# A change to a kernel

A Trainium2 kernel in raw Bass. Each change is traced through the code before it is run; then its result is given, and at the end why.

## The inputs

From the reference program:

~~~python
kernel_name = 'mk_gps_d1_gnn_r8_5834b6'
~~~

The reference program's inputs, by name, type and shape:

~~~text
x: float32 [6250, 256]
src: int32 [106250]
dst: int32 [106250]
L0_gnn_ln_w: float32 [256]
L0_gnn_ln_b: float32 [256]
L0_gnn_W1: float32 [256, 512]
L0_gnn_att_src1: float32 [8, 64]
L0_gnn_att_dst1: float32 [8, 64]
L0_gnn_b1: float32 [512]
L0_gnn_W2: float32 [512, 256]
L0_gnn_att_src2: float32 [1, 256]
L0_gnn_att_dst2: float32 [1, 256]
L0_gnn_b2: float32 [256]
L0_mix_t: float32 [4]
L0_mix_w_qkv: float32 [256, 384]
L0_mix_mem_kv: float32 [2, 4, 32, 4]
L0_mix_w_out: float32 [128, 256]
L0_mix_b_out: float32 [256]
L0_mix_g_out: float32 [256]
L0_mix_g_pre: float32 [256]
L0_ffn_gate_w: float32 [256, 8]
L0_ffn_gate_b: float32 [8]
L0_ffn_w1: float32 [8, 256, 1024]
L0_ffn_b1: float32 [8, 1024]
L0_ffn_w2: float32 [8, 1024, 256]
L0_ffn_b2: float32 [8, 256]
~~~

## The kernel

This version passes the check below. Parts that the changes do not touch are left out, as marked.

~~~python
from contextlib import ExitStack
import math
import concourse.bass as bass
from concourse import mybir
F32 = mybir.dt.float32
I32 = mybir.dt.int32
BF16 = mybir.dt.bfloat16
ALU = mybir.AluOpType
ACT = mybir.ActivationFunctionType
X = mybir.AxisListType.X
RMAX = bass.bass_isa.ReduceOp.max
IndexOn = bass.IndirectOffsetOnAxis
P = 128
N, D = 6250, 256
TILES = -(-N // P)
# ... lines 16 to 22 left out
SLOTS = 2 * GROUPS + CROSS
KT = 4
PG = GROUPS // KT
VPB = CROSS // KT
# ... lines 27 to 37 left out
EPS = 1e-5
# ... lines 39 to 43 left out
EXPERTS, FF = 8, 1024
CAP = -(-5 * N // (4 * EXPERTS))
CT = -(-CAP // P)
ROWX = 2 * D + 4
AT_W, AT_ID, AT_R, AT_NM = 2 * D, 2 * D + 1, 2 * D + 2, 2 * D + 3
REC = ROWX - D
NOBODY = float(1 << 20)
# ... lines 51 to 108 left out
        self.eng, self.sem, self.base, self.n = eng, sem, 0, 0
    def at(self, base):
        self.base, self.n = base, 0
    def link(self, ins):
        self.n += 1
        ins.then_inc(self.sem, 1)
        self.eng.wait_ge(self.sem, self.base + self.n)
# ... lines 116 to 126 left out
def one(ap, axis, n):
    shape = list(ap.shape)
    shape.insert(axis, n)
    return ap.unsqueeze(axis).to_broadcast(shape)
def gps_program(nc, x, src, dst, ln_w, ln_b, W1, att_s1, att_d1, b1, W2, att_s2, att_d2, b2,
# ... lines 132 to 134 left out
    with root:
# ... lines 136 to 139 left out
        xbuf = dram("xbuf", [EXPERTS * CT * P, REC])
# ... lines 141 to 148 left out
            def sb(name, shape, dt=F32):
                return stack.enter_context(nc.sbuf_tensor(name, shape, dt))
            def sem(name):
                taken.append(nc.alloc_semaphore(name=name))
                return taken[-1]
            return sb, sem
        sb, sem = allocator(root)
        PS = root.enter_context(nc.psum_tensor("PS", [P, 8, 512], F32))
# ... lines 157 to 162 left out
        SRC = sb("SRC", [P, SLOTS + VPB], I32)
        DST = sb("DST", [P, SLOTS + VPB])
        TK = sb("TK", [1, STEPS], I32)
        AD2 = sb("AD2", [P, TILES, 2])
        unit = sb("unit", [P, TILES])
        dev = locals()
        with ExitStack() as mid:
# ... lines 170 to 176 left out
            ACC = sb1("ACC1", [P, TILES, ROW1])
            dev.update(W2A=W2A, b1c=b1c, b1m=b1m, AD1=AD1)
            front(nc, allocator, dev, ACC)
            walk(nc, allocator, dev, LAYER1, table1, AD1, ADM, SELF, ACC)
            between(nc, allocator, dev, ACC, AD2)
# ... lines 182 to 186 left out
        dev.update(c1=c1, c2=c2, w1=w1, w2=w2)
        with ExitStack() as tokens:
            sbt, _ = allocator(tokens)
            XR = sbt("XR", [P, TILES, ROWX])
            GW, gb = sbt("GW", [P, 2, EXPERTS]), sbt("gb", [P, EXPERTS])
            gate_in = sem("gate_in")
            dev.update(GW=GW, gb=gb, gate_in=gate_in)
            with ExitStack() as mid:
# ... lines 195 to 197 left out
                ACC = sb2("ACC2", [P, TILES, D + 1])
                walk2(nc, allocator, dev, table2, AD2, ADM, SELF, ACC, XR, weights[:, :])
                weights_in = [sem(f"weights_in{u}") for u in range(2)]
                first_in = [sem(f"e_first_in{i}") for i in range(4)]
                flat, size = XR[:, :, :].rearrange("p t n -> p (t n)"), 2 * CT * REC
                XB = flat[:, 0:size].rearrange("p (u j n) -> p u j n", u=2, j=CT)
                XN = flat[:, size:size + 2 * CT * D].rearrange("p (u j n) -> p u j n", u=2, j=CT)
                deliver(nc, allocator, dev, ACC, XR, weights_in, XB, first_in)
# ... lines 206 to 209 left out
def front(nc, allocator, dev, ACC):
    PS, ident, iota_row, ones, mean, rstd, unit, SRC, DST, TK, AD1 = (dev[k] for k in (
        "PS", "ident", "iota_row", "ones", "mean", "rstd", "unit", "SRC", "DST", "TK", "AD1"))
# ... lines 213 to 216 left out
    with ExitStack() as st:
        sb, sem = allocator(st)
        xt = ACC[:, :, :].rearrange("p t c -> p (t c)")[:, TILES * (ROW1 - D):].rearrange("p (t d) -> p t d", d=D)
        Y = sb("Y", [P, 4, D])
# ... lines 221 to 225 left out
        bn = sb("bn", [P, TILES, 6])
        va, ta, nmr = (sb(n, [P, TILES]) for n in ("va", "ta", "nmr"))
# ... lines 228 to 246 left out
        to_root, rooted, scaled, wa_ready = sem("to_root"), sem("rooted"), sem("scaled"), sem("wa_ready")
# ... lines 248 to 258 left out
        def _(sp):
# ... lines 260 to 265 left out
            with nc.allow_non_contiguous_dma(reason="one destination per group"):
# ... lines 267 to 275 left out
            with nc.allow_non_contiguous_dma(reason="a bias per partition"):
# ... lines 277 to 279 left out
            for t in range(TILES):
                sp.wait_ge(rows_ready, t + 1)
                sp.dma_start(table1[t * P:(t + 1) * P, :], ACC[:, t, :]).then_inc(rows_stored, 16)
# ... lines 283 to 315 left out
        def _(act):
# ... lines 317 to 323 left out
            def root(p):
                act.wait_ge(to_root, p + 1)
                act.activation(ta[:, FROM[p]:FROM[p + 1]], ta[:, FROM[p]:FROM[p + 1]], ACT.Sqrt).then_inc(rooted, 1)
            def normal(t):
# ... lines 328 to 330 left out
                act.activation(Y[:, t % 4, :], xt[:, t, :], ACT.Identity, bias=nmr[:, t:t + 1], scale=rstd[:, t:t + 1]).then_inc(y_ready, 1)
            def copy(t):
# ... lines 333 to 335 left out
                for k in range(2):
                    last = act.activation(YT[:, t % 4, k, :], PS[:, 4 + t % 2, k * P:(k + 1) * P], ACT.Identity, bias=lb[:, k:k + 1], scale=lw[:, k:k + 1])
# ... lines 338 to 347 left out
            for t in range(FROM[1], TILES):
# ... lines 349 to 351 left out
                if t in (7, 16, 26):
                    root((7, 16, 26).index(t) + 2)
                if t == 31:
                    act.wait_ge(to_root, len(PIECES) + 1)
                    act.activation(tu[:, :], tu[:, :], ACT.Sqrt).then_inc(rooted, 1)
# ... lines 357 to 412 left out
        def _(dve):
            own_, fold_, edge_ = Chain(dve, own), Chain(dve, fold_own), Chain(dve, edge_own)
            def statistics(p, some):
                a, b = FROM[p], FROM[p + 1]
                if some[0] == a:
                    dve.wait_ge(x_in[p], 32 if b == TILES else 16)
                for t in some:
                    last = dve.bn_stats(bn[:, t, :], xt[:, t, :])
                if some[-1] == b - 1:
                    own_.link(last)
            def spread(p):
                a, b = FROM[p], FROM[p + 1]
                me, mo, ve, vo = (bn[:, a:b, c] for c in (1, 4, 2, 5))
                own_.link(dve.tensor_tensor(ta[:, a:b], me, mo, ALU.subtract))
                own_.link(dve.scalar_tensor_tensor(ta[:, a:b], ta[:, a:b], 0.25, ta[:, a:b], ALU.mult, ALU.mult))
                own_.link(dve.tensor_tensor(va[:, a:b], ve, vo, ALU.add))
                own_.link(dve.scalar_tensor_tensor(va[:, a:b], va[:, a:b], 1.0 / D, ta[:, a:b], ALU.mult, ALU.add))
                dve.tensor_scalar(ta[:, a:b], va[:, a:b], EPS, None, ALU.add).then_inc(to_root, 1)
                own_.link(dve.tensor_tensor(mean[:, a:b], me, mo, ALU.add))
                own_.link(dve.tensor_scalar(mean[:, a:b], mean[:, a:b], 0.5, None, ALU.mult))
            def scales(p):
                a, b = FROM[p], FROM[p + 1]
                dve.wait_ge(rooted, p + 1)
                own_.link(dve.reciprocal(rstd[:, a:b], ta[:, a:b]))
# ... lines 437 to 452 left out
            def rows(t):
                u = t % 2
                dve.wait_ge(tile_done, t + 1)
                dve.tensor_copy(ACC[:, t, :].rearrange("p (a b) -> p a b", a=2), PS[:, 2 * u:2 * u + 2, 0:HALF])
# ... lines 457 to 465 left out
            def crossings():
                dve.wait_ge(tiles_spread, 1)
                edge_.link(dve.tensor_scalar(junk[:, :], PS[0:CROSS, 6:8, :].rearrange("p a b -> p (a b)")[:, 0:2 * GROUPS], lane[:, :], None,
                                             ALU.is_le, ALU.add, accum_out=slot_f[:, :]))
# ... lines 470 to 475 left out
                edge_.link(dve.tensor_scalar(first_v[:, :], tile_v[:, :], float(P), None, ALU.mult))
            def edges_to_float(k):
                if k == 0:
# ... lines 479 to 481 left out
                    edge_.link(dve.tensor_scalar(first_f[:, :], first_f[:, :], float(P), None, ALU.mult))
                edge_.link(dve.tensor_copy(SF[:, k, :], SE[:, k, :]))
                edge_.link(dve.tensor_copy(DF[:, k, :], DE[:, k, :]))
                edge_.link(dve.tensor_scalar(DF[:, k, :], DF[:, k, :], first_f[:, k:k + 1], None, ALU.subtract))
                dve.tensor_copy(D16[:, k, :], DF[:, k, :]).then_inc(rows_narrow, 1)
                if k == KT - 1:
# ... lines 488 to 490 left out
                    edge_.link(dve.tensor_scalar(DFV[:, :], DFV[:, :], first_v[:, :], None, ALU.subtract))
                    dve.tensor_copy(DV16[:, :], DFV[:, :]).then_inc(rows_narrow, 1)
                    dve.engine_nop().then_inc(edges_float, 1)
            def edge_rows(k):
# ... lines 495 to 500 left out
                dve.tensor_copy(halves(DST[:, part]), ps[:, 1, :, :, :]).then_inc(edge_copied, 1)
            def across_rows():
# ... lines 503 to 506 left out
                dve.tensor_copy(by_block(DST[:, 0:SLOTS])[:, :, 4 * SEAT:HALF_SLOTS], by_block(PS[:, 6, CROSS:2 * CROSS]))
# ... lines 508 to 515 left out
            def unit_first():
                own_.link(dve.tensor_tensor(tv[:, :], rstd[:, :], rstd[:, :], ALU.mult))
                own_.link(dve.tensor_tensor(tv[:, :], tv[:, :], va[:, :], ALU.mult))
                dve.tensor_scalar(tu[:, :], tv[:, :], float(D), None, ALU.mult).then_inc(to_root, 1)
            def unit_last():
                dve.wait_ge(rooted, len(PIECES) + 1)
# ... lines 522 to 529 left out
            def some(t, first, per, p):
                a = FROM[p] + per * (t - first)
                if first <= t and a < FROM[p + 1]:
                    statistics(p, range(a, min(a + per, FROM[p + 1])))
            statistics(0, range(0, FROM[1]))
            spread(0)
            attention(0, lambda: scales(0))
            attention(1)
            statistics(1, range(FROM[1], FROM[2]))
            for t in range(TILES):
                rows(t)
                if t == 0:
                    spread(1)
# ... lines 543 to 549 left out
                if t in (4, 13, 23):
                    spread((4, 13, 23).index(t) + 2)
                if t in (6, 15, 25):
                    scales((6, 15, 25).index(t) + 2)
# ... lines 554 to 587 left out
def walk(nc, allocator, dev, layer, table, AD, ADM, SELF, ACC, arena=None):
    PS, ident, iota_row, ones, SRC, DST, TK = (dev[k] for k in (
        "PS", "ident", "iota_row", "ones", "SRC", "DST", "TK"))
# ... lines 591 to 598 left out
    with ExitStack() as st:
        sb, sem = allocator(st)
# ... lines 601 to 614 left out
        spread = sem(tag + "spread")
# ... lines 616 to 627 left out
        xspread = sb("x" + tag + "spread", [P, H])
# ... lines 629 to 684 left out
        def _(act):
# ... lines 686 to 693 left out
            def scale_last(n, r):
                if H == 8:
                    act.wait_ge(weighed, n + 1)
                    for h in range(H):
                        at, w = h // 4 * HALF + h % 4 * C1, h // 4 * HALF + 4 * C1 + h % 4
                        feat = G[:, r, B - 1, at:at + C1]
                        last = act.activation(feat, feat, ACT.Copy, scale=G[:, r, B - 1, w:w + 1])
                    last.then_inc(act_scaled, 1)
            def scale_own(t):
                for h in range(H):
                    at = h // 4 * HALF + h % 4 * C1
                    last = act.activation(ACC[:, t, at:at + C1], ACC[:, t, at:at + C1], ACT.Copy, scale=SELF[:, t, h:h + 1])
# ... lines 706 to 715 left out
            act.activation(ACC[:, :, :].rearrange("p t (a c) -> p (t a) c", a=2)[:, :, 4 * C1:],
# ... lines 717 to 737 left out
        def _(pe):
            def spread_nodes(n):
# ... lines 740 to 748 left out
                last.then_inc(spread, 1)
# ... lines 750 to 784 left out
        def _(dve):
            def one_hot(n, half):
                two = slice(2 * half, 2 * half + 2)
                last = dve.tensor_tensor(S[:, n % RING, two, :], one(iota_row[:, :], 1, 2), one(DST[:, n * B + 2 * half:n * B + 2 * half + 2], 2, P), ALU.is_equal)
# ... lines 789 to 795 left out
            def logits(n, between=lambda b: None):
                r = n % RING
                dve.wait_ge(spread, n + 1)
# ... lines 799 to 812 left out
                dve.scalar_tensor_tensor(z, z, shift[:, 0:1], node[:, r % 2, :, H:2 * H], ALU.subtract, ALU.subtract).then_inc(z_ready, 1)
                between(3)
            def scale(n, b):
# ... lines 816 to 823 left out
                last = dve.tensor_tensor(feat, feat, one(weight, 3, C1), ALU.mult)
                if b > 0:
                    last.then_inc(scaled, 1)
            def merge(t, at, k, _, slots):
                dve.wait_ge(summed, k + 1)
                acc = ACC[:, bass.ds(t, 1), :].rearrange("p t (a c) -> p (t a) c", a=2)
                dve.tensor_tensor(acc, acc, PS[:, 2 * at:2 * at + 2, 0:HALF], ALU.add).then_inc(merged, 1)
            def scale_own(a, b):
                for t in range(a, b):
                    feat = ACC[:, t, :].rearrange("p (a c) -> p a c", a=2)[:, :, 0:4 * C1].rearrange("p a (h c) -> p a h c", h=4)
                    weight = SELF[:, t, :].rearrange("p (a h) -> p a h", a=2)
                    dve.tensor_tensor(feat, feat, one(weight, 3, C1), ALU.mult).then_inc(own_scaled, 1)
            left = []
            def step(n, hots=True, more=True):
                mine = list(zip(tiles_of(mybir.EngineType.DVE, n), seats_of(n, 3), steps_of(n)))
                scale(n + 1, 0)
                scale(n + 1, 1)
# ... lines 841 to 844 left out
                scale(n + 1, 2)
# ... lines 846 to 871 left out
            dve.tensor_tensor(XZ[:, :, :], one(exta[:, 0:H], 1, TILES), AD[:, :, H:2 * H], ALU.add).then_inc(bound_own, 1)
            dve.tensor_tensor(S[:, 0:4, :, :].rearrange("p r b q -> p (r b) q"), one(iota_row[:, :], 1, 4 * B),
                              one(DST[:, 0:4 * B], 2, P), ALU.is_equal).then_inc(hot, 4)
            dve.wait_ge(flag_ready, 1)
            with dve.If(dve.value_load(wide[0:1, 0:1], min_val=0, max_val=1) > 0):
# ... lines 877 to 881 left out
                def largest(k, slots):
                    t = dve.value_load(TK[0:1, bass.ds(k, 1)], min_val=0, max_val=TILES - 1)
                    xown_.at(1 + slots[0] * per)
                    for s in slots:
                        dve.wait_ge(xfetched, 16 * s + 16)
                        xown_.link(dve.tensor_scalar(XS[:, :], iota_row[:, :], DST[:, bass.ds(s, 1)], None, ALU.is_equal))
                        xown_.link(dve.tensor_scalar(off[:, :], XS[:, :], 1.0, BIG, ALU.subtract, ALU.mult))
# ... lines 889 to 915 left out
            dve.tensor_tensor(XZ[:, :, :], MX[:, :, :], ADM[:, :, H:2 * H], ALU.subtract).then_inc(xz_ready, 1)
            dve.wait_ge(shift_ready, 1)
            split_.link(dve.tensor_scalar(ADM[:, :, H:2 * H], ADM[:, :, H:2 * H], shift[:, 0:1], None, ALU.subtract))
            split_.link(dve.tensor_copy(parts[:, :, 0, :], ADM[:, :, :]))
            split_.link(dve.tensor_tensor(rest[:, :, :], ADM[:, :, :], parts[:, :, 0, :], ALU.subtract))
            split_.link(dve.tensor_copy(parts[:, :, 1, :], rest[:, :, :]))
            split_.link(dve.tensor_tensor(rest[:, :, :], rest[:, :, :], parts[:, :, 1, :], ALU.subtract))
# ... lines 923 to 929 left out
            for b in range(B - 1):
                scale(0, b)
# ... lines 932 to 954 left out
def walk2(nc, allocator, dev, table, AD, ADM, SELF, ACC, XR, rings):
    PS, ident, iota_row, ones, SRC, DST, TK = (dev[k] for k in (
        "PS", "ident", "iota_row", "ones", "SRC", "DST", "TK"))
# ... lines 958 to 967 left out
    with ExitStack() as st:
        sb, sem = allocator(st)
# ... lines 970 to 983 left out
        st_ready, spread, z_ready, weighed, scaled, summed, merged, own, split, parts_ready = (
            sem("w1_" + n) for n in ("st_ready", "spread", "z_ready", "weighed", "scaled", "summed", "merged",
                                     "logit_own", "split", "parts_ready"))
        early = carver(XR[:, :, :].rearrange("p t n -> p (t n)"))
# ... lines 988 to 1021 left out
        r1, nmr, nmu, ss = (sb(n, [P, TILES]) for n in ("mix_r1", "mix_nmr", "mix_nmu", "mix_ss"))
# ... lines 1023 to 1043 left out
        def raw(t):
            return XR[:, bass.ds(t, 1), 0:D].rearrange("p a b -> p (a b)")
        def skip(t):
            return XR[:, bass.ds(t, 1), D:2 * D].rearrange("p a b -> p (a b)")
        @block.sync
        def _(sp):
# ... lines 1050 to 1072 left out
            def clear(e):
# ... lines 1074 to 1076 left out
                sp.dma_start(rows, one(blank[:, :], 1, CT)).then_inc(cleared, 16)
            def raw_rows(c):
                if c == 0:
                    sp.wait_ge(cleared, 16 * EXPERTS)
                    sp.wait_ge(cw_ready, 1)
                a, b = 7 * c, min(7 * c + 7, TILES - 1)
                sp.dma_start(XR[:, a:b, 0:D], x[a * P:b * P, :].rearrange("(t p) n -> p t n", p=P)).then_inc(xc_in[c], 16)
                if c == 6:
                    sp.dma_start(XR[0:LAST, TILES - 1, 0:D], x[(TILES - 1) * P:N, :]).then_inc(xc_in[6], 16)
# ... lines 1086 to 1091 left out
            for n in range(NB):
# ... lines 1093 to 1105 left out
                if 64 <= n < 64 + 2 * EXPERTS and n % 2 == 0:
# ... lines 1107 to 1129 left out
        def _(act):
# ... lines 1131 to 1133 left out
            def keys(a):
                def normal(t):
                    if t.among(TILES):
# ... lines 1137 to 1142 left out
                        act.activation(YA[:, t.slot(2), :], XA[:, t.slot(6), :], ACT.Identity, bias=column(nmu, t.n), scale=column(unit, t.n)).then_inc(a_y, 1)
# ... lines 1144 to 1158 left out
            def context(a):
                def exps(g):
                    if g.among(PAIRS):
# ... lines 1162 to 1167 left out
                        act.activation(KX[:, g.slot(2), 0:w], KE[:, bass.ds(g.n * 2 * P, w)], ACT.Exp, bias=nkm[:, :],
                                       accum_out=kg[:, bass.ds(g.n, 1)]).then_inc(b_exp, 1)
# ... lines 1170 to 1178 left out
            def queries(a, phase):
                def normal(t):
                    if t.among(TILES):
# ... lines 1182 to 1187 left out
                        act.activation(YC[:, :], raw(t.n), ACT.Identity, bias=column(nmu, t.n), scale=column(unit, t.n)).then_inc(c_y, 1)
# ... lines 1189 to 1194 left out
                def exps(t):
                    if t.among(TILES):
                        act.wait_ge(c_max, t.n + 1)
                        s = t.slot(2)
                        for h in range(MH):
                            last = act.activation(q[:, s, h * MD:(h + 1) * MD], PS[:, 3, h * MD:(h + 1) * MD], ACT.Exp,
                                                  bias=nqm[:, s, h:h + 1], accum_out=qs[:, s, h:h + 1])
# ... lines 1202 to 1208 left out
                def keep(t):
                    if t.among(TILES):
                        act.wait_ge(c_o, t.n + 1)
                        act.activation(skip(t.n), PS[:, 3, 2 * P:2 * P + D], ACT.Copy)
                        act.activation(PS[:, 3, 2 * P:2 * P + D], PS[:, 3, 2 * P:2 * P + D], ACT.Square, accum_out=column(ss, t.n)).then_inc(c_ot, 1)
                def root(t):
                    if t.base % 6 == 0 and t.among(TILES):
# ... lines 1216 to 1218 left out
                        act.activation(ss[:, bass.ds(t.n, w)], ss[:, bass.ds(t.n, w)], ACT.Sqrt).then_inc(c_root, 1)
# ... lines 1220 to 1227 left out
            for at in range(HALFWAY, TILES, 4):
                some = range(at, min(at + 4, TILES))
                act.activation(ACC[:, some[0]:some[-1] + 1, :], ones[:, 0:1].unsqueeze(1).to_broadcast([P, len(some), W]),
                               ACT.Copy, scale=0.0).then_inc(zeroed, 1)
# ... lines 1232 to 1256 left out
        def _(pe):
            def spread_nodes(b_, t=None):
# ... lines 1259 to 1267 left out
                last.then_inc(spread, 1)
# ... lines 1269 to 1410 left out
        def _(dve):
            mix_ = Chain(dve, mix_own)
            def turned_hot(b_):
                u, v = divmod(b_.slot(2 * CHUNK), CHUNK)
                dve.wait_ge(row_in[u], b_.round(2 * CHUNK) * 16 + 16)
                if not b_.fixed or b_.base > 2:
                    dve.wait_ge(spread, b_.n - 2)
                dve.tensor_scalar(ST[:, b_.slot(3), :, :].rearrange("p b e -> p (b e)"), DR[:, u, v, :], lanes[:, 0:1], None, ALU.is_equal).then_inc(st_ready, 1)
            def logits(n, r, rounds, between=lambda b: None):
                dve.wait_ge(spread, n + 1)
# ... lines 1421 to 1431 left out
                dve.tensor_tensor(z, z, node[:, r % 2, :, 1:2], ALU.subtract).then_inc(own, 1)
# ... lines 1433 to 1435 left out
            def scale(n, r, j):
                dve.wait_ge(weighed, n + 1)
                for b in (2 * j, 2 * j + 1):
                    last = dve.tensor_scalar(SW[:, r % 2, b, :], iota_row[:, :], DST[:, bass.ds(n * B + b, 1)],
                                             PW[:, r, b, :], ALU.is_equal, ALU.mult)
                last.then_inc(scaled, 1)
            def merge(at, k, _, slots):
# ... lines 1443 to 1445 left out
                acc = ACC[:, bass.ds(t, 1), :].rearrange("p t c -> p (t c)")
                dve.tensor_tensor(acc, acc, PS[:, SUMS[at], 0:W], ALU.add).then_inc(merged, 1)
            def step(b, more=True):
                n, r = b.n, b.slot(RING)
                scale(n + 1, (r + 1) % RING, 0)
                if not b.fixed or n > 0:
                    merge(seats_of(b.back(1), len(SUMS))[-1], *steps_of(b.back(1))[-1])
                scale(n + 1, (r + 1) % RING, 1)
# ... lines 1454 to 1458 left out
            def prepare(m):
# ... lines 1460 to 1464 left out
                if m == 1:
                    dve.tensor_scalar(r1[:, :], rstd[:, :], 1.0, None, ALU.add)
# ... lines 1467 to 1469 left out
                if m == 2:
                    dve.tensor_scalar(go[:, :], go[:, :], 16.0, None, ALU.mult)
                    dve.tensor_scalar(bo[:, :], bo[:, :], 1.0 / MH, None, ALU.mult)
                    dve.memset(XR[:, TILES - 1, 0:D], 0.0)
# ... lines 1474 to 1477 left out
            def add_mine(t, b):
                if t.among(TILES):
# ... lines 1480 to 1483 left out
                    acc = ACC[:, bass.ds(t.n, 1), :].rearrange("p t c -> p (t c)")
# ... lines 1485 to 1510 left out
            def queries(a, phase):
# ... lines 1512 to 1516 left out
                def share(t):
                    if t.among(TILES):
# ... lines 1519 to 1523 left out
                        dve.tensor_tensor(qv, qv, one(qs[:, s, :], 2, MD), ALU.mult).then_inc(c_qn, 1)
# ... lines 1525 to 1533 left out
                def finish(t):
                    if t.among(TILES):
# ... lines 1536 to 1538 left out
                        finish_.link(dve.scalar_tensor_tensor(o, raw(t.n), column(r1, t.n), o, ALU.mult, ALU.add))
# ... lines 1540 to 1555 left out
            dve.memset(ACC[:, 0:HALFWAY, :], 0.0).then_inc(zeroed, 1)
# ... lines 1557 to 1562 left out
            bound_.link(dve.tensor_copy(MX[:, :, :], one(exta[:, 0:1], 1, TILES)))
# ... lines 1564 to 1567 left out
            with dve.If(dve.value_load(wide[0:1, 0:1], min_val=0, max_val=1) > 0):
# ... lines 1569 to 1571 left out
                def largest(k, slots):
                    t = dve.value_load(TK[0:1, bass.ds(k, 1)], min_val=0, max_val=TILES - 1)
                    xown_.at(1 + slots[0] * 5)
                    for s in slots:
                        dve.wait_ge(xfetched, 16 * s + 16)
                        xown_.link(dve.tensor_scalar(XS[:, :], iota_row[:, :], DST[:, bass.ds(s, 1)], None, ALU.is_equal))
                        xown_.link(dve.tensor_scalar(off[:, :], XS[:, :], 1.0, BIG, ALU.subtract, ALU.mult))
# ... lines 1579 to 1598 left out
            dve.tensor_tensor(XZ[:, :, :], XZ[:, :, :], ADM[:, :, 1:2], ALU.subtract).then_inc(xz_ready, 1)
            split_ = Chain(dve, split)
            split_.link(dve.tensor_copy(parts[:, :, 0, :], ADM[:, :, :]))
            split_.link(dve.tensor_tensor(rest[:, :, :], ADM[:, :, :], parts[:, :, 0, :], ALU.subtract))
            split_.link(dve.tensor_copy(parts[:, :, 1, :], rest[:, :, :]))
            split_.link(dve.tensor_tensor(rest[:, :, :], rest[:, :, :], parts[:, :, 1, :], ALU.subtract))
# ... lines 1605 to 1608 left out
            scale(0, 0, 0)
            scale(0, 0, 1)
# ... lines 1611 to 1626 left out
def between(nc, allocator, dev, ACC, AD2):
    PS, ident, table1, table2 = (dev[k] for k in ("PS", "ident", "table1", "table2"))
# ... lines 1629 to 1634 left out
    with ExitStack() as st:
        sb, sem = allocator(st)
        RD = sb("RD", [P, TILES, H1])
# ... lines 1638 to 1648 left out
        def by_head(t):
            return ACC[:, t, :].rearrange("p (a c) -> p a c", a=2)[:, :, 0:4 * C1].rearrange("p a (h c) -> p a h c", h=4)
        def columns(t, k):
            at = k // 2 * HALF + k % 2 * P
            return ACC[:, t, at:at + P]
# ... lines 1654 to 1661 left out
        def _(dve):
            own_ = Chain(dve, own)
            def denominators(a, b):
                sums = ACC[:, a:b, :].rearrange("p t (a c) -> p t a c", a=2)[:, :, :, 4 * C1:]
                own_.link(dve.reciprocal(RD[:, a:b, :].rearrange("p t (a h) -> p t a h", a=2), sums))
            def quotient(t):
                o4 = by_head(t)
                dve.tensor_tensor(o4, o4, one(RD[:, t, :].rearrange("p (a h) -> p a h", a=2), 3, C1), ALU.mult).then_inc(q_ready, 1)
# ... lines 1670 to 1680 left out
            def quotients(g):
                for t in members(g):
                    quotient(t)
# ... lines 1684 to 1687 left out
                    elu(g, k)
            denominators(0, FIRST[4])
            quotients(0)
            quotients(1)
            for g in range(GR):
                ahead = members(g + 2) if g + 2 < GR else ()
                def some(k):
                    if k < len(ahead):
                        quotient(ahead[k])
                curve(g, some)
                if g == 1:
                    denominators(FIRST[4], TILES)
        @block.scalar
        def _(act):
            def exps(g, k):
                i, n = FT * g + k, P * len(members(g))
                act.wait_ge(turned, i + 1)
                if i >= 4:
                    act.wait_ge(el_ready, i - 3)
                act.activation(EX[:, i % 4, 0:n], PS[:, i % BANKS, 0:n], ACT.Exp, bias=b1c[:, k:k + 1]).then_inc(ex_ready, 1)
            def rows(t):
                act.wait_ge(rows_done, t + 1)
                if t >= 4:
                    act.wait_ge(stored[t % 4], 16 * (t // 4))
                act.activation(row[:, t % 4, 0:1 + D], PS[:, BANKS + t % 2, 0:1 + D], ACT.Copy)
                act.activation(AD2[:, t, :], PS[:, BANKS + t % 2, 0:D + 2:D + 1], ACT.Copy).then_inc(rows_ready, 1)
            def store(t):
                act.wait_ge(rows_ready, t + 1)
                act.dma_start(table2[t * P:(t + 1) * P, :], row[:, t % 4, :]).then_inc(stored[t % 4], 16)
            act.wait_ge(units, 1)
            for k in range(FT):
                exps(0, k)
            for k in range(FT):
                exps(1, k)
            rows(0)
            for g in range(1, GR):
                mine = members(g)
                for k in range(FT):
                    if g + 1 < GR:
                        exps(g + 1, k)
                    if k < len(mine):
                        store(mine[k] - 1)
                        rows(mine[k])
            store(TILES - 1)
        @block.tensor
        def _(pe):
            def turn(g, k):
                i, who = FT * g + k, members(g)
                pe.wait_ge(q_ready, who[-1] + 1)
                if i >= BANKS:
                    pe.wait_ge(r_ready, i - BANKS + 1)
                for j, t in enumerate(who):
                    last = pe.transpose(PS[:, i % BANKS, j * P:(j + 1) * P], columns(t, k), ident[:, :])
                last.then_inc(turned, 1)
            def product(g, t):
                j = t - FIRST[g]
                pe.wait_ge(el_ready, FT * g + FT)
                if t > 1:
                    pe.wait_ge(rows_ready, t - 1)
                for k in range(FT):
                    last = pe.matmul(PS[:, BANKS + t % 2, 0:ROW2], ELT[:, g % 2, k, j * P:(j + 1) * P], W2A[:, k, :],
                                     start=k == 0, stop=k == FT - 1)
                last.then_inc(rows_done, 1)
            for g in range(2):
                for k in range(FT):
                    turn(g, k)
            product(0, 0)
            for g in range(1, GR):
                if g + 1 < GR:
                    turn(g + 1, 0)
                    turn(g + 1, 1)
                for j, t in enumerate(members(g)):
                    product(g, t)
                    if j < 2 and g + 1 < GR:
                        turn(g + 1, j + 2)
def load_weights(sp, dev, e, u, done):
    def at(a):
        return a[bass.ds(e, 1)]
    sp.dma_start(dev["w1"][:, u, :, :], at(dev["ew1"]).rearrange("a (k p) f -> p (a k) f", p=P)).then_inc(done, 16)
    sp.dma_start(dev["c1"][:, u, :], at(dev["eb1"]).rearrange("a (k p) -> p (a k)", p=P)).then_inc(done, 16)
# ... lines 1768 to 1774 stand in the diff
    LASTG = len(PARTS) - 1
    NOWHERE = float(1 << 20)
    assert AT[-1] == TILES
# ... lines 1778 to 1785 stand in the diff
        order = sb("order", [P, EXPERTS])
        XT = sb("XT1", [P, 4, 2, P])
        lmax, first, psum_, place, full = (sb(n, [P, TILES]) for n in ("lmax", "first", "psum_", "place", "full"))
        spare = carver(dev["SRC"][:, :].bitcast(F32))
        EXL, CU = spare("EXL", [P, TILES, EXPERTS]), spare("CU", [P, TILES, EXPERTS])
        LG = dev["DST"][:, 6 * TILES:(6 + EXPERTS) * TILES].rearrange("p (t e) -> p t e", e=EXPERTS)
        OH = sb("OH", [P, TILES, EXPERTS], BF16)
        BASE = sb("BASE", [P, len(PARTS), EXPERTS], BF16)
        MORE = sb("MORE", [P, EXPERTS])
        put = sb("put", [P, TILES], I32)
        tri = sb("tri", [P, P], BF16)
# ... lines 1797 to 1803 stand in the diff
        block = st.enter_context(nc.Block())
        @block.sync
        def _(sp):
            with nc.allow_non_contiguous_dma(reason="a bias per partition"):
                load_weights(sp, dev, 0, 0, weights_in[0])
            sp.wait_ge(written, 16 * (len(PARTS) + 1))
            for r in range(4):
                sp.wait_ge(placed[r], 16 * len(range(r, TILES, 4)))
            for i in range(4):
                sp.dma_start(XB[:, 0, 2 * i:2 * i + 2, :],
                             xbuf[2 * i * P:2 * (i + 1) * P, :].rearrange("(j p) n -> p j n", p=P)).then_inc(first_in[i], 16)
        @block.gpsimd
        def _(pool):
            pool.memset(ones16[:, :], 1.0).then_inc(consts, 1)
            pool.affine_select(out=tri[:, :], in_=ones[:, :], compare_op=ALU.is_gt, fill=0.0,
                               base=0, pattern=[[1, P]], channel_multiplier=-1).then_inc(consts, 1)
            pool.iota(lane[:, :], [[0, 1]], base=0, channel_multiplier=1, allow_small_or_imprecise_dtypes=True).then_inc(consts, 1)
            pool.iota(order[:, :], [[-1, EXPERTS]], base=EXPERTS, channel_multiplier=0, allow_small_or_imprecise_dtypes=True).then_inc(consts, 1)
            pool.iota(XR[:, :, AT_ID], [[P, TILES]], base=0, channel_multiplier=1, allow_small_or_imprecise_dtypes=True).then_inc(record, 1)
            pool.wait_ge(record, 1)
            for g in range(len(PARTS)):
                pool.wait_ge(put_ready, g + 1)
                for t in range(AT[g], AT[g + 1]):
                    pool.indirect_dma_start(xbuf, IndexOn(ap=put[:, t:t + 1], axis=0), XR[:, t, D:], None,
                                            bounds_check=EXPERTS * CAP - 1, oob_is_err=False).then_inc(placed[t % 4], 16)
            for r in range(4):
                pool.wait_ge(placed[r], 16 * len(range(r, TILES, 4)))
        @block.vector
        def _(dve):
            own_ = Chain(dve, own)
            own_.link(dve.reciprocal(RD[:, :], ACC[:, :, D]))
# ... lines 1835 to 1868 stand in the diff
                raw = PS[:, 2 + g % 2, 0:w * EXPERTS].rearrange("p (t e) -> p t e", e=EXPERTS)
                def each(column):
# ... lines 1871 to 1879 stand in the diff
                own_.link(dve.tensor_tensor(LG[:, s, :], LG[:, s, :], all_(gb[:, :]), ALU.add))
                own_.link(dve.tensor_reduce(lmax[:, s], LG[:, s, :], X, ALU.max))
                own_.link(dve.tensor_tensor(CU[:, s, :], LG[:, s, :], each(lmax[:, s]), ALU.is_equal))
                dve.tensor_tensor(EXL[:, s, :], LG[:, s, :], each(lmax[:, s]), ALU.subtract).then_inc(shifted, 1)
                own_.link(dve.tensor_tensor(CU[:, s, :], CU[:, s, :], all_(order[:, :]), ALU.mult))
                own_.link(dve.tensor_reduce(first[:, s], CU[:, s, :], X, ALU.max))
                dve.tensor_tensor(OH[:, s, :], all_(order[:, :]), each(first[:, s]), ALU.is_equal).then_inc(hot, 1)
                dve.wait_ge(hot, g + 1)
                if g < LASTG:
                    own_.link(dve.tensor_reduce(MORE[:, :], OH[:, s, :].rearrange("p t e -> p e t"), X, ALU.add))
                    own_.link(dve.tensor_tensor(BASE[:, g + 1, :], BASE[:, g, :], MORE[:, :], ALU.add))
            def assign(g):
                s, w = slice(AT[g], AT[g + 1]), PARTS[g]
                dve.wait_ge(counted, g + 1)
                own_.link(dve.tensor_tensor(CU[:, s, :], PS[:, 4 + g % 2, 0:w * EXPERTS].rearrange("p (t e) -> p t e", e=EXPERTS), OH[:, s, :], ALU.mult))
                own_.link(dve.tensor_reduce(place[:, s], CU[:, s, :], X, ALU.add))
                own_.link(dve.tensor_scalar(full[:, s], place[:, s], float(CAP), NOWHERE, ALU.is_ge, ALU.mult))
                if g == LASTG:
                    own_.link(dve.tensor_scalar(lane[:, :], lane[:, :], float(LAST), NOWHERE, ALU.is_ge, ALU.mult))
                    own_.link(dve.tensor_tensor(full[:, TILES - 1:TILES], full[:, TILES - 1:TILES], lane[:, :], ALU.add))
                own_.link(dve.scalar_tensor_tensor(place[:, s], first[:, s], -float(CAP), place[:, s], ALU.mult, ALU.add))
                dve.wait_ge(exped, g + 1)
                own_.link(dve.tensor_reduce(psum_[:, s], EXL[:, s, :], X, ALU.add))
# ... lines 1903 to 1908 stand in the diff
                    upto = min(AT[g + 1] + more, TILES)
                    sums(done, upto)
                    done = upto
                    then(g)
        @block.scalar
        def _(act):
            def copy(t):
                act.wait_ge(turned, t + 1)
# ... lines 1917 to 1926 stand in the diff
                act.activation(EXL[:, s, :], EXL[:, s, :], ACT.Exp).then_inc(exped, 1)
                if g < LASTG:
                    act.dma_start(out[a * P:b * P, :].rearrange("(t p) n -> p t n", p=P), XR[:, s, D:2 * D]).then_inc(written, 16)
# ... lines 1930 to 1937 stand in the diff
                    if g > 0 and t == AT[g] + LEAD:
                        weights(g - 1)
            weights(LASTG)
        @block.tensor
        def _(pe):
            def turn(t):
                pe.wait_ge(x1_ready, t + 1)
                if t > 1:
                    pe.wait_ge(copied, t - 1)
                for k in range(2):
                    last = pe.transpose(PS[:, t % 2, k * P:(k + 1) * P], XR[:, t, D + k * P:D + (k + 1) * P], ident[:, :])
                last.then_inc(turned, 1)
            def product(t, g):
                at = (t - AT[g]) * EXPERTS
                pe.wait_ge(copied, t + 1)
                for k in range(2):
                    last = pe.matmul(PS[:, 2 + g % 2, at:at + EXPERTS], XT[:, t % 4, k, :], GW[:, k, :], start=k == 0, stop=k == 1)
                last.then_inc(lg_done, 1)
            def count(g):
                a, b, w = AT[g], AT[g + 1], PARTS[g]
                pe.wait_ge(hot, g + 1)
                place_ = PS[:, 4 + g % 2, 0:w * EXPERTS]
                pe.matmul(place_, tri[:, :], OH[:, a:b, :].rearrange("p t e -> p (t e)"), start=True, stop=False)
                pe.matmul(place_.rearrange("p (t e) -> p t e", e=EXPERTS), ones16[:, :], one(BASE[:, g, :], 1, w), start=False, stop=False)
                for i in range(w - 1):
                    later = place_[:, (i + 1) * EXPERTS:].rearrange("p (t e) -> p t e", e=EXPERTS)
                    last = pe.matmul(later, ones16[:, :], one(OH[:, a + i, :], 1, w - 1 - i), start=False, stop=i == w - 2)
                last.then_inc(counted, 1)
            pe.wait_ge(loaded, 32)
            for k in range(2):
                last = pe.matmul(PS[:, 6, 0:EXPERTS], ones[:, :], GW[:, k, :], start=k == 0, stop=k == 1)
            last.then_inc(gate_sum, 1)
            pe.wait_ge(consts, 2)
            for g in range(len(PARTS)):
                a, b = AT[g], AT[g + 1]
                for t in range(a, b):
                    turn(t)
                    if t > 0:
                        product(t - 1, g if t > a else g - 1)
                    if g > 0 and t == a + LEAD:
                        count(g - 1)
            product(TILES - 1, LASTG)
            count(LASTG)
def experts(nc, allocator, dev, weights_in, XB, XN, first_in):
    PS, ident, xbuf, out = (dev[k] for k in ("PS", "ident", "xbuf", "out"))
    w1, w2, c1, c2 = (dev[k] for k in ("w1", "w2", "c1", "c2"))
    KF = FF // P
    CH = [(0, 512), (512, CAP - 512)]
    REST = CAP - (CT - 1) * P
    with ExitStack() as st:
        sb, sem = allocator(st)
        XT = sb("XT", [P, 2, CT * P])
        HT = sb("HT", [P, KF, CAP])
        who = sb("who", [P, 2, CT], I32)
        Y = sb("Ye", [P, 4, D])
        CW = sb("CWe", [P, 4, D])
        CL = sb("CL", [P, 2, D])
        YX = sb("YX", [P, 2, D])
        number = sb("numb", [P, 2, D], I32)
        finite = sb("fini", [P, 2, D], I32)
        O = sb("Oe", [P, 4, D])
        rows_in = [sem(f"e_rows_in{u}") for u in range(2)]
        scattered = [sem(f"e_scattered{r}") for r in range(4)]
        nobody, passed, released = sem("e_nobody"), sem("e_passed"), sem("e_released")
        turned, copied, up, relu, down, own, o_ready = (sem("e_" + n) for n in ("turned", "copied", "up", "relu", "down", "own", "o_ready"))
        y_ready, who_ready = sem("e_y_ready"), sem("e_who_ready")
        bias_ready, under = sem("e_bias_ready"), sem("e_under")
        normed, ready = sem("e_normed"), sem("e_ready")
        block = st.enter_context(nc.Block())
        PER = 4
        def rows_of(j):
            return P if j < CT - 1 else REST
        def later(e, u):
            return (e - (2 if u == 0 else 1)) * 8 + 16
        @block.sync
        def _(sp):
            def load_rows(e, u):
                sp.dma_start(XB[:, u, :, :], xbuf[bass.ds(e * CAP, CT * P), :].rearrange("(j p) n -> p j n", p=P)).then_inc(rows_in[u], 16)
            load_rows(1, 1)
            with nc.allow_non_contiguous_dma(reason="a bias per partition"):
                load_weights(sp, dev, 1, 1, weights_in[1])
            for e, u in tiles(sp, 0, EXPERTS - 2, 2):
                sp.wait_ge(o_ready, CT * e + CT)
                load_rows(e + 2, u)
                with nc.allow_non_contiguous_dma(reason="a bias per partition"):
                    load_weights(sp, dev, e + 2, u, weights_in[u])
        @block.tensor
        def _(pe):
# ... lines 2026 to 2062 left out
            for e, u in tiles(pe, 1, EXPERTS - 1, 2):
# ... lines 2064 to 2066 left out
            e = EXPERTS - 1
# ... lines 2068 to 2070 left out
        def _(act):
            def norm(u, j):
                act.activation(XN[:, u, j, :], XB[:, u, j, 0:D], ACT.Identity, bias=XB[:, u, j, AT_NM - D:AT_NM - D + 1],
                               scale=XB[:, u, j, AT_R - D:AT_R - D + 1]).then_inc(normed, 1)
            def expert(e, u, more=True):
# ... lines 2076 to 2078 left out
                for c, (at, n) in enumerate(CH):
                    for f in range(KF):
                        act.wait_ge(up, 2 * KF * e + KF * c + f + 1)
                        act.activation(HT[:, f, at:at + n], PS[:, 2 + f % 2, 0:n], ACT.Relu, bias=c1[:, u, f:f + 1]).then_inc(relu, 1)
# ... lines 2083 to 2089 left out
                for j in range(CT):
# ... lines 2091 to 2093 left out
                    act.activation(CW[0:n, r, :], c2[0:n, u, :], ACT.Copy, scale=XB[0:n, u, j, AT_W - D:AT_W - D + 1]).then_inc(bias_ready, 1)
# ... lines 2095 to 2102 left out
            for e, u in tiles(act, 1, EXPERTS - 1, 2):
                expert(e, u)
            expert(EXPERTS - 1, (EXPERTS - 1) % 2, more=False)
        @block.gpsimd
        def _(pool):
            for e, u in tiles(pool, 0, EXPERTS, 2):
# ... lines 2109 to 2114 left out
            for r in range(4):
                pool.wait_ge(scattered[r], 32 * EXPERTS)
        @block.vector
        def _(dve):
# ... lines 2119 to 2124 left out
            def finish(e, u):
# ... lines 2126 to 2136 left out
                for j in range(CT):
                    n, v, r = rows_of(j), j % 2, j % 4
                    y, c, z, x1 = Y[0:n, r, :], CL[0:n, v, :], YX[0:n, v, :], XB[0:n, u, j, 0:D]
# ... lines 2140 to 2146 left out
                    dve.tensor_tensor(z, y, x1, ALU.add)
                    own_.link(dve.tensor_tensor(c, c, x1, ALU.add))
# ... lines 2149 to 2162 left out
            for e, u in tiles(dve, 1, EXPERTS - 1, 2):
                copy(e + 1)
                finish(e, u)
            finish(EXPERTS - 1, (EXPERTS - 1) % 2)
# ... lines 2167 to 2191 left out
~~~

## The check

Each version is built for the chip and then run in the instruction-level simulator with its race detector on. The run must end, and the outputs must be finite and agree with the reference within bounds. A version can fail by a data race, a semaphore race, a deadlock, NaN or inf, wrong values, a read of memory that it has not written, or a refusal by the build. The simulator fills memory that was never written with NaN and refuses most reads of bytes that still belong to an earlier tile.

## Change 1, to the kernel above

~~~diff
--- before.py
+++ after.py
@@ -1768,7 +1768,7 @@
     sp.dma_start(dev["c2"][:, u, :], at(dev["eb2"]).rearrange("a n -> (a n)").partition_broadcast(P)).then_inc(done, 16)
     sp.dma_start(dev["w2"][:, u, :, :], at(dev["ew2"]).rearrange("a (k p) n -> p (a k) n", p=P)).then_inc(done, 16)
 PARTS = (4, 5, 8, 14, 10, 8)
-AHEAD, LEAD, ROOT = 3, 3, 2
+AHEAD, LEAD, ROOT, SQUARES = 3, 3, 2, 2
 def deliver(nc, allocator, dev, ACC, XR, weights_in, XB, first_in):
     PS, ident, ones, iota_row, xbuf, out = (dev[k] for k in ("PS", "ident", "ones", "iota_row", "xbuf", "out"))
     AT = [sum(PARTS[:g]) for g in range(len(PARTS) + 1)]
@@ -1778,8 +1778,8 @@
     with ExitStack() as st:
         sb, sem = allocator(st)
         RD = dev["rstd"]
-        bn = dev["DST"][:, 0:6 * TILES].rearrange("p (t a) -> p t a", a=6)
-        me, va, ta = (sb(n, [P, TILES]) for n in ("me1", "va1", "ta1"))
+        total, squares, ta = (sb(n, [P, TILES]) for n in ("total1", "squares1", "ta1"))
+        gone, eps = sb("gone1", [P, 3, D]), sb("eps1", [P, 1])
         r1, nm = XR[:, :, AT_R], XR[:, :, AT_NM]
         GW, gb, loaded = dev["GW"], dev["gb"], dev["gate_in"]
         gs = sb("gs", [P, EXPERTS])
@@ -1797,7 +1797,7 @@
         ones16 = sb("ones16", [P, P], BF16)
         lane = sb("lane", [P, 1])
         x1_ready, own, record = sem("r_x1_ready"), sem("r_own"), sem("r_record")
-        to_root, rooted = sem("g_to_root"), sem("g_rooted")
+        squared, rooted, eps_ready = sem("g_squared"), sem("g_rooted"), sem("g_eps")
         turned, copied, lg_done, gate_sum = sem("g_turned"), sem("g_copied"), sem("lg_done"), sem("g_gate_sum")
         shifted, exped, hot, counted, put_ready, consts = (sem("t_" + n) for n in ("shifted", "exped", "hot", "counted", "put", "consts"))
         placed, written = [sem(f"d_placed{r}") for r in range(4)], sem("d_written")
@@ -1835,34 +1835,20 @@
             def x1(t):
                 return XR[:, t, D:2 * D]
             def quotient(t):
-                dve.scalar_tensor_tensor(x1(t), ACC[:, t, 0:D], RD[:, t:t + 1], x1(t), ALU.mult, ALU.add).then_inc(x1_ready, 1)
-            def statistics(t):
-                dve.wait_ge(x1_ready, t + 1)
-                return dve.bn_stats(bn[:, t, :], x1(t))
+                dve.scalar_tensor_tensor(x1(t), ACC[:, t, 0:D], RD[:, t:t + 1], x1(t), ALU.mult, ALU.add,
+                                         accum_out=total[:, t:t + 1]).then_inc(x1_ready, 1)
             def sums(a, b):
                 for t in range(a, b):
-                    if t == 0:
-                        quotient(0)
-                    if t + 1 < TILES:
-                        quotient(t + 1)
-                    last = statistics(t)
-                    if t + 1 in AT:
-                        own_.link(last)
-                        spread(AT.index(t + 1) - 1)
-            def spread(g):
+                    quotient(t)
+            def means(g):
                 s, w = slice(AT[g], AT[g + 1]), PARTS[g]
                 if g == 0:
                     dve.wait_ge(consts, 4)
                     dve.wait_ge(loaded, 32)
                     dve.wait_ge(gate_sum, 1)
-                    own_.link(dve.tensor_scalar(gs[:, :], PS[:, 6, 0:EXPERTS], 0.5, None, ALU.mult))
-                own_.link(dve.tensor_tensor(ta[:, s], bn[:, s, 1], bn[:, s, 4], ALU.subtract))
-                own_.link(dve.scalar_tensor_tensor(ta[:, s], ta[:, s], 0.25, ta[:, s], ALU.mult, ALU.mult))
-                own_.link(dve.tensor_tensor(va[:, s], bn[:, s, 2], bn[:, s, 5], ALU.add))
-                own_.link(dve.tensor_scalar(va[:, s], va[:, s], 1.0 / D, EPS, ALU.mult, ALU.add))
-                dve.tensor_tensor(ta[:, s], ta[:, s], va[:, s], ALU.add).then_inc(to_root, 1)
-                own_.link(dve.tensor_tensor(me[:, s], bn[:, s, 1], bn[:, s, 4], ALU.add))
-                own_.link(dve.tensor_tensor(LG[:, s, :], one(me[:, s], 2, EXPERTS), one(gs[:, :], 1, w), ALU.mult))
+                    own_.link(dve.tensor_scalar(gs[:, :], PS[:, 6, 0:EXPERTS], 1.0 / D, None, ALU.mult))
+                dve.wait_ge(x1_ready, AT[g + 1])
+                own_.link(dve.tensor_tensor(LG[:, s, :], one(total[:, s], 2, EXPERTS), one(gs[:, :], 1, w), ALU.mult))
             def choose(g):
                 a, b, w = AT[g], AT[g + 1], PARTS[g]
                 s = slice(a, b)
@@ -1871,9 +1857,10 @@
                     return one(column, 2, EXPERTS)
                 def all_(row):
                     return one(row, 1, w)
+                means(g)
                 dve.wait_ge(rooted, g + 1)
                 own_.link(dve.reciprocal(r1[:, s], ta[:, s]))
-                own_.link(dve.scalar_tensor_tensor(nm[:, s], me[:, s], -0.5, r1[:, s], ALU.mult, ALU.mult))
+                own_.link(dve.scalar_tensor_tensor(nm[:, s], total[:, s], -1.0 / D, r1[:, s], ALU.mult, ALU.mult))
                 dve.wait_ge(lg_done, b)
                 own_.link(dve.tensor_tensor(LG[:, s, :], raw, LG[:, s, :], ALU.subtract))
                 own_.link(dve.tensor_tensor(LG[:, s, :], LG[:, s, :], each(r1[:, s]), ALU.mult))
@@ -1903,6 +1890,7 @@
                 own_.link(dve.reciprocal(XR[:, s, AT_W], psum_[:, s]))
                 dve.scalar_tensor_tensor(put[:, s], full[:, s], float(EXPERTS * CAP), place[:, s], ALU.add, ALU.add).then_inc(put_ready, 1)
             own_.link(dve.memset(BASE[:, 0, :], 0.0))
+            dve.memset(eps[:, :], EPS).then_inc(eps_ready, 1)
             done = 0
             for g in range(len(PARTS)):
                 for more, then in ((AHEAD, choose), (AHEAD + 2, assign)):
@@ -1917,10 +1905,18 @@
                 if t > 3:
                     act.wait_ge(lg_done, t - 3)
                 act.activation(XT[:, t % 4, :, :], PS[:, t % 2, 0:2 * P].rearrange("p (k q) -> p k q", k=2), ACT.Copy).then_inc(copied, 1)
+            def square(t):
+                if t < TILES:
+                    act.wait_ge(x1_ready, t + 1)
+                    if t >= 3:
+                        act.wait_ge(squared, t - 2)
+                    act.activation(gone[:, t % 3, :], XR[:, t, D:2 * D], ACT.Square, bias=total[:, t:t + 1], scale=-float(D),
+                                   accum_out=squares[:, t:t + 1]).then_inc(squared, 1)
             def root(g):
                 s = slice(AT[g], AT[g + 1])
-                act.wait_ge(to_root, g + 1)
-                act.activation(ta[:, s], ta[:, s], ACT.Sqrt).then_inc(rooted, 1)
+                act.wait_ge(eps_ready, 1)
+                act.wait_ge(squared, AT[g + 1])
+                act.activation(ta[:, s], squares[:, s], ACT.Sqrt, bias=eps[:, 0:1], scale=float(D) ** -3).then_inc(rooted, 1)
             def weights(g):
                 a, b, s = AT[g], AT[g + 1], slice(AT[g], AT[g + 1])
                 act.wait_ge(shifted, g + 1)
@@ -1930,8 +1926,11 @@
                 else:
                     act.dma_start(out[a * P:(b - 1) * P, :].rearrange("(t p) n -> p t n", p=P), XR[:, a:b - 1, D:2 * D]).then_inc(written, 16)
                     act.dma_start(out[(b - 1) * P:N, :], XR[0:LAST, b - 1, D:2 * D]).then_inc(written, 16)
+            for t in range(SQUARES):
+                square(t)
             for g in range(len(PARTS)):
                 for t in range(AT[g], AT[g + 1]):
+                    square(t + SQUARES)
                     copy(t)
                     if t == AT[g + 1] - ROOT:
                         root(g)
~~~

### Trace

1. The hunks in order:
   - Constants: `SQUARES = 2` joins `AHEAD, LEAD, ROOT = 3, 3, 2`.
   - Buffers: the `bn` view over DST, `me` and `va` go. `total`, `squares` [P, TILES], `gone` [P, 3, D] and `eps` [P, 1] come.
   - Semaphores: `to_root` goes. `squared` and `eps_ready` come.
   - DVE sums: `quotient` gains `accum_out=total[:, t:t+1]`. `statistics` and `spread` go. `sums(a, b)` now issues `quotient(t)` for a..b-1 only, where the old one also issued `quotient(t + 1)`.
   - DVE `means(g)`: fills `gs` from PS bank 6 and LG from `total`. It is called inside `choose`, and `nm` now reads `total`.
   - DVE start: memset of `eps`.
   - ACT: `square(t)` reads x1 and `total`, and writes `gone` and `squares`. `root(g)` reads `squares` and `eps`.
   - ACT loop: squares 0 and 1 come first, then `square(t + SQUARES)` before each `copy(t)`.

2. Arithmetic. `Square` of `-D*x + total` is D²(mean − x)². Summed over 256 columns it is D³·var. `root` scales by `float(D) ** -3`, adds `eps` as bias and takes the root: sqrt(var + EPS), as before. `nm` is −total/D·r1, the same as the old −0.5·(me+mo)·r1. The gate term was (2·mean)(0.5·sum) and is now total·(sum/D). All three agree.

3. Operands. `bias=total[:, t:t+1]` and `bias=eps[:, 0:1]` are [P, 1] SBUF pointers, and the scales are immediates. The Trainium skill's ScalarE page allows each of them, and also an accumulator output. `total[:, t]` is written by quotient t before `x1_ready` reaches t+1, and `square(t)` waits `t + 1`. `eps` is written before `eps_ready`, which root awaits. `squares` is written by the accumulator of `square`.

4. Could the ring `gone[:, t % 3, :]` be rewritten too early? `square(3)` waits `squared` at 1, so square 0 is complete; `square(48)` waits 46, which covers square 45, the former user of slot 0. The distance of three is covered.

5. Could root read a square that is not done? `root(0)` is issued at t = 4 − 2 = 2, after squares 0..4 have been issued. It waits `squared` ≥ 4. Only ACT increments this count, and the Trainium skill calls ACT's queue strict FIFO. Squares 0..3 are the first four increments.

6. Removed waits. The DVE's own wait on `x1_ready` in `statistics` is replaced in `means` by `dve.wait_ge(x1_ready, AT[g + 1])`. For g = 0 that is 4, before `total[:, 0:4]` is read. `means(0)` keeps the waits on `consts`, `loaded` and `gate_sum` before the DVE uses `order`, `gb` and bank 6. LG keeps its columns from 6·TILES on, and nothing now uses the columns of `bn`.

7. Space: `gone` adds 3·256·4 = 3072 bytes per partition and `eps` a padded few. The total cannot be formed from the printed lines, and the growth is small.

8. Progress of the pipeline. AT = 0, 4, 9, 17, 31, 41, 49. The DVE loop runs `sums(done, upto)` with `upto = min(AT[g + 1] + more, TILES)`, then `choose` (more = 3) or `assign` (more = 5). Can ACT's look-ahead of two tiles always be fed before the DVE blocks?

   First trip, g = 0, choose: upto = 7, quotients 0..6, `x1_ready` = 7. `choose(0)` needs `rooted` ≥ 1 and `lg_done` ≥ 4. ACT does squares 0 and 1, then t = 0: square 2, copy 0; t = 1: square 3, copy 1; t = 2: square 4 (needs 5), copy 2, root 0; t = 3: square 5 (needs 6), copy 3. PE then issues product 3 after turn 4, which needs `x1_ready` 5 and `copied` 3. `lg_done` reaches 4. `choose(0)` passes and posts `shifted` = 1 and `hot` = 1.

9. Second stage, g = 0, assign: upto = 4 + 5 = 9, so `sums(7, 9)` issues quotients 7 and 8. `x1_ready` = 9 in all. The old `sums` would have issued quotient 9 as well, giving 10.
   `assign(0)` then waits `counted` ≥ 1 and later `dve.wait_ge(exped, g + 1)`, that is `exped` ≥ 1.

10. Who gives `counted` 1? PE `count(0)` comes at t = 4 + LEAD = 7, after turn 7 (`x1_ready` 8) and product 6 (`copied` 7). ACT's copy 6 follows square 8, which needs `x1_ready` 9: present. So `counted` arrives.

11. Who gives `exped` 1? Only `weights(0)` on ACT, issued under `if g > 0 and t == AT[g] + LEAD`, so at g = 1, t = 7. In that trip the first line is `square(t + SQUARES)` = `square(9)`, which executes `act.wait_ge(x1_ready, 10)`. The count is 9. Quotient 9 is the only source of the tenth increment, and it is issued in the next `sums(9, 12)`, after `assign(0)` returns.
    So ACT waits at square 9 for DVE's quotient 9. DVE waits in `assign(0)` for `exped` 1, which stands behind square 9 in ACT's own stream. The waits execute in stream order, so nothing passes them.

12. Could another increment open this? `x1_ready` is incremented in `quotient` alone, and `exped` in `weights` alone. The guard `if t < TILES` does not skip 9. PE goes on to turn 8 at most and raises neither semaphore. The cycle holds regardless of timing.

13. Weighing: the arithmetic, ring, accumulator and root waits close. The look-ahead of `AHEAD + 2` yields nine rows, while ACT needs ten before its first exponentials. This stop is certain on every schedule and lies before any output of tile group 1. The forecast is a deadlock between DVE and ACT in `deliver`.

Verdict before the run: it deadlocks (chance of passing: 3 in 100).

### Result

The version deadlocked.

~~~text
DeadlockException: Deadlock detected!
simulate(): machine quiescent with 20 timeline(s) still parked — deadlock:
  Core 0: ACT waits for DVE, DVE waits for ACT.
  The program has branches, so an instruction said to be still to come may never run.
  Core 0: ACT is stuck at I-59227 (EventSemaphore, just before kernel.py:1913): r_x1_ready (Sem192) is 9 and must be >= 10. DVE I-58915 (TensorScalarPtr, kernel.py:1838
~~~

## Trying a fix

Step 11 found it. The message, cut after the DVE line 1838, has ACT at line 1913 with `r_x1_ready` 9 where 10 is needed: square 9 before `weights(0)`. The look-ahead must fit `AHEAD + 2` = `LEAD` + 2, so `SQUARES` has to be 1; the DVE schedule stays.

~~~diff
--- before.py
+++ after.py
@@ -1769,5 +1769,5 @@
     sp.dma_start(dev["w2"][:, u, :, :], at(dev["ew2"]).rearrange("a (k p) n -> p (a k) n", p=P)).then_inc(done, 16)
 PARTS = (4, 5, 8, 14, 10, 8)
-AHEAD, LEAD, ROOT, SQUARES = 3, 3, 2, 2
+AHEAD, LEAD, ROOT, SQUARES = 3, 3, 2, 1
 def deliver(nc, allocator, dev, ACC, XR, weights_in, XB, first_in):
     PS, ident, ones, iota_row, xbuf, out = (dev[k] for k in ("PS", "ident", "ones", "iota_row", "xbuf", "out"))
~~~

At t = AT[g] + 3 ACT now needs `x1_ready` AT[g] + 5, exactly what the preceding `assign` stage has issued. `root(g)` at AT[g + 1] - 2 comes right after `square(AT[g + 1] - 1)`, so its count can be reached, also for the last group. No margin is left in either place. The remaining risk is a fault that the deadlock hid, such as the first use of the accumulated total or its rounding; space is unchanged. Chance of passing: 87 in 100.

The patched version passed the check.

The pass confirms that ACT now reaches `weights(g - 1)` with the rows issued before `assign`; no chip ran the patched version. It cures the fault and gives up one square of look-ahead. "`SQUARES` has to be 1" is too strong: it holds only with the other constants and the order of the calls kept. By the printed counts, `AHEAD + 3` in the `assign` stage would also admit `SQUARES = 2`; no run tested it.

## Why change 1 failed

The rule comes from the code's counts: before `weights(g - 1)`, ACT may ask for no more quotients than DVE issued before `assign(g - 1)`, so `LEAD + SQUARES + 1` may not exceed `AHEAD + 2`. Before the change, ACT had no wait of its own on `x1_ready`; its copies followed PE's `turned`. The same waits would stop a chip too (not run), since the cycle does not depend on timing.

The trace in hindsight. The forecast was right. Steps 9 to 11 decided it, and the recount of the quotients agrees with them. The result bears out the point in step 12 that no other increment opens the wait. It gives no figure for the space total in step 7, which rests on left-out lines, but the build did reach the simulator. The patched version, which keeps the same squares, accumulators and ring, supports the closures of steps 2 to 6.

To carry over. When per-tile work with a look-ahead is moved to another engine, count at each blocking wait of the producer how many items it has issued, and compare that with the highest item the consumer must pass before it releases that wait. The place of the new wait within the loop trip counts as one item.
